# Additive attention pooling, masked item logits and a two-pass softmax

A Trainium2 kernel in raw Bass, and a series of changes to it. Each change is traced through the code, then its result is given.

The tensor engine forms all the queries and then keys for two rows per step; the scalar engine applies tanh and exponentials, the vector engine weighs the tanh values by `ve` and pools the rows into `ctx_now`, and Pool copies each body of four steps into `ctx_t` and `denom`. In the early bodies Pool also scatters `MASKED` into the zeroed DRAM tensor `mask_bias`, one column of offsets at a time. The second phase multiplies the concatenated features by the item matrix in chunks of 500 columns, in two halves of two row tiles; the vector engine adds the mask and takes each chunk's maximum, and the scalar engine writes exponentials to `probs`. Pool scales and stores the first half in groups of five chunks while the scalar engine refills `probs` with the second half, following `stored_a`. Each engine runs its own queue, and counted semaphores order all reads and writes across them.

## The inputs

The reference program's inputs, by name, type and shape:

~~~text
r_last_memory: float32 [512, 512]
r_all_memory: float32 [512, 200, 512]
r_mask: int32 [512, 50]
L0_rec_item_matrix_transpose: float32 [1024, 12500]
L0_rec_We: float32 [512, 512]
L0_rec_Ue: float32 [512, 512]
L0_rec_Ve: float32 [1, 512]
~~~

## The kernel

This version passes the check below.

~~~python
from contextlib import ExitStack
import numpy as np
import concourse.bass as bass
from concourse import mybir
ALU = mybir.AluOpType
ACT = mybir.ActivationFunctionType
AX_X = mybir.AxisListType.X
F32 = mybir.dt.float32
F32R = mybir.dt.float32r
BF16 = mybir.dt.bfloat16
I32 = mybir.dt.int32
U32 = mybir.dt.uint32
P = 128
MASKED = -1000000000.0
STEP_ROWS = 2
SLOTS = 4
CHUNK = 500
PIECE = 2
GROUP = 5
def wait(eng, sem, count):
    if not isinstance(count, int) or count > 0:
        eng.wait_ge(sem, count)
def attention_rank(nc, x_l, last_l, we_l, ue_l, ve_l, items_l, hist, out):
    STEPS, _, KT, COLS = x_l.shape
    S = COLS // STEP_ROWS
    B = last_l.shape[2]
    H = KT * P
    BODIES = STEPS // SLOTS
    BODY_ROWS = SLOTS * STEP_ROWS
    CHUNKS, PIECES = items_l.shape[0:2]
    ITEMS = CHUNKS * CHUNK
    HIST = hist.shape[1]
    ROW_TILES = B // P
    HALVES = 2
    RT = ROW_TILES // HALVES
    HALF = RT * P
    GROUPS = CHUNKS // GROUP
    CT = PIECES * PIECE
    COLUMNS = ROW_TILES * HIST
    SCATTER_BODIES = COLUMNS // SLOTS
    assert B == STEPS * STEP_ROWS == BODIES * BODY_ROWS and CHUNKS == GROUPS * GROUP
    assert CT == 2 * KT and SCATTER_BODIES * SLOTS == COLUMNS and SCATTER_BODIES < BODIES
    mask_bias = nc.dram_tensor("mask_bias", (B * ITEMS, 1), BF16, kind="Internal").ap()
    mask_rows = mask_bias.rearrange("(b i) o -> b (i o)", b=B)
    with ExitStack() as ctx:
        def sb(name, shape, dt):
            return ctx.enter_context(nc.sbuf_tensor(name, shape, dt))
        def sem(name):
            return ctx.enter_context(nc.semaphore(name))
        def shared(name, shape, dt):
            start = -(-nc.sbuf_base // 32) * 32
            tensor = sb(name, shape, dt)
            taken = [start]
            def under(name, shape, dt):
                at = taken[0]
                taken[0] = at + 4 * int(np.prod(shape[1:]))
                assert taken[0] <= start + 4 * int(np.prod(tensor.shape[1:]))
                return nc.alloc_sbuf_tensor_at(name, shape, dt, offset=at)
            return tensor, under
        we_at = -(-nc.sbuf_base // 32) * 32
        probs, under_probs = shared("probs", [P, RT, ITEMS], F32)
        th = [under_probs(f"th{s}", [P, KT, COLS], F32) for s in range(2)]
        we_raw = nc.alloc_sbuf_tensor_at("we_raw", [P, KT, H], F32, offset=we_at)
        x = [under_probs(f"x{s}", [P, KT, COLS], F32) for s in range(SLOTS)]
        x_hi = [under_probs(f"x_hi{s}", [P, KT, COLS], F32R) for s in range(2)]
        x_lo = [under_probs(f"x_lo{s}", [P, KT, COLS], F32R) for s in range(2)]
        ue_hi = under_probs("ue_hi", [P, KT, H], F32R)
        ue_lo = under_probs("ue_lo", [P, KT, H], F32R)
        q_t = under_probs("q_t", [P, KT, B], F32)
        weighted = under_probs("weighted", [P, 2, COLS], F32)
        weighted_hi = under_probs("weighted_hi", [P, 2, COLS], F32R)
        weighted_lo = under_probs("weighted_lo", [P, 2, COLS], F32R)
        ctx_t = sb("ctx_t", [P, KT, B], F32)
        denom = sb("denom", [P, B], F32)
        cat_hi = sb("cat_hi", [P, CT, B], F32R)
        cat_lo = sb("cat_lo", [P, CT, B], F32R)
        item = sb("item", [P, PIECES, PIECE, CHUNK], F32)
        item_hi, under_item_hi = shared("item_hi", [P, PIECES, PIECE, CHUNK], F32R)
        item_lo, under_item_lo = shared("item_lo", [P, PIECES, PIECE, CHUNK], F32R)
        last = under_item_hi("last", [P, KT, B], F32)
        ue_raw = under_item_lo("ue_raw", [P, KT, H], F32)
        masks = sb("masks", [P, RT, CHUNK], BF16)
        raw_logits = sb("raw_logits", [P, RT, CHUNK], F32)
        attn = sb("attn", [P, 2, COLS], F32)
        ones_f = sb("ones_f", [P, P], F32)
        ones = sb("ones", [P, P], F32R)
        ve = sb("ve", [P, KT], F32)
        q_now = sb("q_now", [P, KT, BODY_ROWS], F32)
        ctx_now = sb("ctx_now", [P, KT, BODY_ROWS], F32)
        denom_now = sb("denom_now", [P, BODY_ROWS], F32)
        neg_max = sb("neg_max", [P, 2, STEP_ROWS], F32)
        hist_i = under_item_lo("hist_i", [P, ROW_TILES, HIST], I32)
        hist_f = under_item_lo("hist_f", [P, ROW_TILES, HIST], F32)
        hist_t = under_item_lo("hist_t", [P, ROW_TILES, HIST], F32)
        row_base = under_item_lo("row_base", [P, ROW_TILES, HIST], F32)
        where = sb("where", [P, COLUMNS], U32)
        where_now = sb("where_now", [P, SLOTS], U32)
        where_body = sb("where_body", [P, SLOTS], U32)
        zero = sb("zero", [P, 1], U32)
        masked_const = sb("masked_const", [P, 1], BF16)
        chunk_neg_max = sb("chunk_neg_max", [P, HALVES, RT, CHUNKS], F32)
        chunk_sum = sb("chunk_sum", [P, HALVES, RT, CHUNKS], F32)
        chunk_factor = sb("chunk_factor", [P, HALVES, RT, CHUNKS], F32)
        chunk_scale = sb("chunk_scale", [P, HALVES, RT, CHUNKS], F32)
        row_neg_max = sb("row_neg_max", [P, HALVES, RT], F32)
        row_sum = sb("row_sum", [P, HALVES, RT], F32)
        row_rec = sb("row_rec", [P, HALVES, RT], F32)
        junk = sb("junk", [P, HALVES, RT, CHUNKS], F32)
        k_ps = ctx.enter_context(nc.psum_tensor("k_ps", [P, KT, 512], F32))
        score_ps = ctx.enter_context(nc.psum_tensor("score_ps", [P, 2, 512], F32))
        logit_ps = ctx.enter_context(nc.psum_tensor("logit_ps", [P, RT, 512], F32))
        we_loaded = sem("we_loaded")
        ue_loaded = sem("ue_loaded")
        ve_loaded = sem("ve_loaded")
        last_loaded = sem("last_loaded")
        hist_loaded = sem("hist_loaded")
        x_loaded = [sem(f"x_loaded{s}") for s in range(SLOTS)]
        ones_set = sem("ones_set")
        zeros_set = sem("zeros_set")
        mask_zeroed = sem("mask_zeroed")
        where_step = sem("where_step")
        where_copied = sem("where_copied")
        scattered = sem("scattered")
        mask_complete = sem("mask_complete")
        q_made = sem("q_made")
        q_copied = sem("q_copied")
        q_staged = sem("q_staged")
        ue_hi_made = sem("ue_hi_made")
        ue_lo_made = sem("ue_lo_made")
        x_hi_made = sem("x_hi_made")
        x_lo_made = sem("x_lo_made")
        keys_made = sem("keys_made")
        tanh_made = sem("tanh_made")
        weighted_made = sem("weighted_made")
        weighted_hi_made = sem("weighted_hi_made")
        weighted_lo_made = sem("weighted_lo_made")
        scores_made = sem("scores_made")
        neg_max_made = sem("neg_max_made")
        attn_made = sem("attn_made")
        ctx_made = sem("ctx_made")
        ctx_copied = sem("ctx_copied")
        denom_ready = sem("denom_ready")
        ctx_scaled = sem("ctx_scaled")
        cat_hi_made = sem("cat_hi_made")
        cat_lo_made = sem("cat_lo_made")
        item_loaded = [sem(f"item_loaded{p}") for p in range(PIECES)]
        item_hi_made = [sem(f"item_hi_made{p}") for p in range(PIECES)]
        item_lo_made = [sem(f"item_lo_made{p}") for p in range(PIECES)]
        mask_loaded = [sem(f"mask_loaded{r}") for r in range(RT)]
        logits_made = [sem(f"logits_made{r}") for r in range(RT)]
        item_used = [sem(f"item_used{p}") for p in range(PIECES - 1)] + [logits_made[RT - 1]]
        logits_out = [sem(f"logits_out{r}") for r in range(RT)]
        neg_made = [sem(f"neg_made{r}") for r in range(RT)]
        exp_made = [sem(f"exp_made{r}") for r in range(RT)]
        row_max_made = sem("row_max_made")
        factor_made = sem("factor_made")
        sum_made = sem("sum_made")
        rec_made = sem("rec_made")
        scale_made = sem("scale_made")
        scaled_pool = sem("scaled_pool")
        scaled_dve = sem("scaled_dve")
        scaled_act = sem("scaled_act")
        stored_a = sem("stored_a")
        stored_sp = sem("stored_sp")
        stored_act = sem("stored_act")
        out_halves = out.rearrange("(h r p) i -> h p r i", h=HALVES, r=RT)
        def rows_of(half, rt):
            return slice((half * RT + rt) * P, (half * RT + rt + 1) * P)
        block = ctx.enter_context(nc.Block())
        @block.sync
        def _(sp):
            sp.dma_start(x[0][:], x_l[0]).then_inc(x_loaded[0], 16)
            sp.dma_start(last[:], last_l).then_inc(last_loaded, 16)
            sp.dma_start(x[1][:], x_l[1]).then_inc(x_loaded[1], 16)
            sp.dma_start(hist_i[:], hist.rearrange("(r p) j -> p r j", p=P)).then_inc(hist_loaded, 16)
            for s in range(2, SLOTS):
                sp.dma_start(x[s][:], x_l[s]).then_inc(x_loaded[s], 16)
            sp.wait_ge(zeros_set, 1)
            zeros = item[:].rearrange("p a b c -> p (a b c)").bitcast(BF16)
            width = ITEMS // 2
            for r in range(ROW_TILES):
                for c in range(2):
                    sp.dma_start(mask_rows[r * P:(r + 1) * P, c * width:(c + 1) * width],
                                 zeros[:, 0:width]).then_inc(mask_zeroed, 16)
            with sp.Fori(1, BODIES) as i:
                for u in range(SLOTS):
                    sp.wait_ge(ctx_made, (i * SLOTS + (u + 1 - SLOTS)) * STEP_ROWS)
                    sp.dma_start(x[u][:], x_l[i * SLOTS + u]).then_inc(x_loaded[u], 16)
            sp.wait_ge(mask_zeroed, 16 * 2 * ROW_TILES)
            for pc in range(PIECES):
                sp.dma_start(item[:, pc], items_l[0, pc]).then_inc(item_loaded[pc], 16)
            for half in range(HALVES):
                with sp.Fori(1 if half == 0 else 0, CHUNKS) as c:
                    for pc in range(PIECES):
                        sp.wait_ge(item_hi_made[pc], c + half * CHUNKS)
                        sp.wait_ge(item_lo_made[pc], c + half * CHUNKS)
                        sp.dma_start(item[:, pc], items_l[c, pc]).then_inc(item_loaded[pc], 16)
            for g in range(GROUPS):
                sp.wait_ge(scaled_dve, g + 1)
                cols = slice(g * GROUP * CHUNK, (g + 1) * GROUP * CHUNK)
                sp.dma_start(out[rows_of(HALVES - 1, 0), cols], probs[:, 0, cols]).then_inc(stored_sp, 16)
            sp.wait_ge(stored_sp, 16 * GROUPS)
        @block.gpsimd
        def _(pool):
            nc.gpsimd.memset(item[:], 0.0).then_inc(zeros_set, 1)
            nc.gpsimd.memset(ones_f[:], 1.0).then_inc(ones_set, 1)
            nc.gpsimd.memset(masked_const[:], MASKED).then_inc(where_step, 1)
            nc.gpsimd.memset(zero[:], 0).then_inc(where_step, 1)
            for r in range(ROW_TILES):
                nc.gpsimd.iota(row_base[:, r], pattern=[[0, HIST]], base=r * P * ITEMS,
                               channel_multiplier=ITEMS,
                               allow_small_or_imprecise_dtypes=True).then_inc(where_step, 1)
            done = [2 + ROW_TILES]
            def link(instruction):
                instruction.then_inc(where_step, 1)
                done[0] += 1
                pool.wait_ge(where_step, done[0])
            outside = float(B * ITEMS + 1)
            pool.wait_ge(hist_loaded, 16)
            link(nc.gpsimd.tensor_scalar(hist_t[:], hist_i[:], 0.0, float(ITEMS), ALU.is_lt, ALU.mult))
            link(nc.gpsimd.tensor_copy(hist_f[:], hist_i[:]))
            link(nc.gpsimd.tensor_tensor(hist_f[:], hist_f[:], hist_t[:], ALU.add))
            link(nc.gpsimd.tensor_scalar(hist_t[:], hist_f[:], 0.0, None, ALU.is_ge))
            link(nc.gpsimd.tensor_tensor(row_base[:], row_base[:], hist_f[:], ALU.add))
            link(nc.gpsimd.tensor_scalar(hist_f[:], hist_f[:], float(ITEMS), None, ALU.is_lt))
            link(nc.gpsimd.tensor_tensor(hist_t[:], hist_t[:], hist_f[:], ALU.mult))
            link(nc.gpsimd.tensor_scalar(row_base[:], row_base[:], -outside, None, ALU.add))
            link(nc.gpsimd.tensor_tensor(row_base[:], row_base[:], hist_t[:], ALU.mult))
            link(nc.gpsimd.tensor_scalar(where[:], row_base[:].rearrange("p r j -> p (r j)"),
                                         outside, None, ALU.add))
            def stage_q(i):
                rows = slice(i * BODY_ROWS, (i + 1) * BODY_ROWS) if isinstance(i, int) \
                    else bass.ds(i * BODY_ROWS, BODY_ROWS)
                nc.gpsimd.tensor_copy(q_now[:], q_t[:, :, rows]).then_inc(q_staged, 1)
            pool.wait_ge(q_copied, KT)
            stage_q(0)
            pool.wait_ge(mask_zeroed, 16 * 2 * ROW_TILES)
            def copies(i, last_body=False):
                if not last_body:
                    pool.wait_ge(tanh_made, (i + 1) * (SLOTS * KT))
                    stage_q(i + 1)
                pool.wait_ge(ctx_made, (i + 1) * (SLOTS * STEP_ROWS))
                rows = bass.ds(i * BODY_ROWS, BODY_ROWS)
                nc.gpsimd.tensor_copy(ctx_t[:, :, rows], ctx_now[:])
                nc.gpsimd.tensor_copy(denom[:, rows], denom_now[:]).then_inc(ctx_copied, 1)
            last_place = nc.gpsimd.to_reg(B * ITEMS - 1)
            with pool.Fori(0, SCATTER_BODIES) as i:
                nc.gpsimd.tensor_copy(where_body[:], where[:, bass.ds(i * SLOTS, SLOTS)]).then_inc(where_copied, 1)
                pool.wait_ge(where_copied, 1)
                for s in range(SLOTS):
                    nc.gpsimd.tensor_tensor(where_now[:, s:s + 1], where_body[:, s:s + 1], zero[:],
                                            ALU.add).then_inc(where_copied, 1)
                    pool.wait_ge(where_copied, 2 + s)
                    nc.gpsimd.indirect_dma_start(
                        out=mask_bias, out_offset=bass.IndirectOffsetOnAxis(ap=where_now[:, s:s + 1], axis=0),
                        in_=masked_const[:], in_offset=None,
                        bounds_check=last_place, oob_is_err=False).then_inc(scattered, 16)
                    pool.wait_ge(scattered, i * (16 * SLOTS) + 16 * (s + 1))
                copies(i)
                pool.sem_clear(where_copied)
            pool.sem_inc(mask_complete, 1)
            with pool.Fori(SCATTER_BODIES, BODIES - 1) as i:
                copies(i)
            copies(BODIES - 1, last_body=True)
            pool.wait_ge(scale_made, RT)
            for g in range(GROUPS):
                for r in range(RT):
                    p = probs[:, r].rearrange("p (c i) -> p c i", i=CHUNK)[:, g * GROUP:(g + 1) * GROUP]
                    scale = chunk_scale[:, 0, r, g * GROUP:(g + 1) * GROUP]
                    nc.gpsimd.tensor_tensor(p, p, scale.unsqueeze(2).to_broadcast([P, GROUP, CHUNK]),
                                            ALU.mult).then_inc(scaled_pool, 1)
                pool.wait_ge(scaled_pool, RT * (g + 1))
                wait(pool, stored_a, 16 * g)
                cols = slice(g * GROUP * CHUNK, (g + 1) * GROUP * CHUNK)
                pool.dma_start(out_halves[0, :, :, cols], probs[:, :, cols]).then_inc(stored_a, 16)
            pool.wait_ge(stored_a, 16 * GROUPS)
        @block.scalar
        def _(act):
            act.dma_start(ue_raw[:], ue_l).then_inc(ue_loaded, 16)
            act.dma_start(we_raw[:], we_l).then_inc(we_loaded, 16)
            act.dma_start(ve[:], ve_l).then_inc(ve_loaded, 16)
            act.wait_ge(ones_set, 1)
            nc.scalar.activation(ones[:], ones_f[:], ACT.Copy).then_inc(ones_set, 1)
            def split_x(i, u):
                act.wait_ge(x_loaded[u % SLOTS], (i + 1) * 16)
                wait(act, keys_made, (i * SLOTS + (u - 1)) * KT)
                nc.scalar.activation(x_hi[u % 2][:], x[u % SLOTS][:], ACT.Copy).then_inc(x_hi_made, 1)
            def split_weighted(i, u):
                act.wait_ge(weighted_made, (i * SLOTS + u) * KT)
                wait(act, scores_made, i * SLOTS + (u - 2))
                nc.scalar.activation(weighted_hi[:, (u - 1) % 2], weighted[:, (u - 1) % 2],
                                     ACT.Copy).then_inc(weighted_hi_made, 1)
            def attention(i, u):
                act.wait_ge(neg_max_made, i * SLOTS + u)
                wait(act, ctx_made, (i * SLOTS + (u - 2)) * STEP_ROWS)
                if u == 1:
                    wait(act, ctx_copied, i)
                for g in range(STEP_ROWS):
                    cols = slice(g * S, (g + 1) * S)
                    row = (u - 1) % SLOTS * STEP_ROWS + g
                    nc.scalar.activation(attn[:, (u - 1) % 2, cols], score_ps[:, (u - 1) % 2, cols], ACT.Exp,
                                         bias=neg_max[:, (u - 1) % 2, g:g + 1],
                                         accum_out=denom_now[:, row:row + 1]).then_inc(attn_made, 1)
            def tanh(i, u, m):
                act.wait_ge(keys_made, (i * SLOTS + u) * KT + (m + 1))
                wait(act, weighted_made, (i * SLOTS + (u - 2)) * KT + (m + 1))
                for g in range(STEP_ROWS):
                    cols = slice(g * S, (g + 1) * S)
                    row = u * STEP_ROWS + g
                    made = nc.scalar.activation(th[u % 2][:, m, cols], k_ps[:, m, cols], ACT.Tanh,
                                                bias=q_now[:, m, row:row + 1])
                made.then_inc(tanh_made, 1)
            def step(i, u, first=False, final=False):
                if not first:
                    split_weighted(i, u)
                if not final:
                    split_x(i + (u + 1) // SLOTS, (u + 1) % SLOTS)
                if u == 0:
                    act.wait_ge(q_staged, i + 1)
                tanh(i, u, 0)
                tanh(i, u, 1)
                if not first:
                    attention(i, u)
                for m in range(2, KT):
                    tanh(i, u, m)
            split_x(0, 0)
            act.wait_ge(ue_loaded, 16)
            for m in range(KT):
                nc.scalar.activation(ue_hi[:, m], ue_raw[:, m], ACT.Copy).then_inc(ue_hi_made, 1)
            for u in range(SLOTS):
                step(0, u, first=(u == 0))
                if u == 1:
                    act.wait_ge(last_loaded, 16)
                    nc.scalar.activation(cat_hi[:, 0:KT], last[:], ACT.Copy).then_inc(cat_hi_made, 1)
            with act.Fori(1, BODIES - 1) as i:
                for u in range(SLOTS):
                    step(i, u)
            for u in range(SLOTS):
                step(BODIES - 1, u, final=(u == SLOTS - 1))
            split_weighted(BODIES, 0)
            def load_mask(half, rt, c):
                act.dma_start(masks[:, rt], mask_rows[rows_of(half, rt), bass.ds(c * CHUNK, CHUNK)]) \
                   .then_inc(mask_loaded[rt], 16)
            def split_item(n, pc):
                act.wait_ge(item_loaded[pc], (n + 1) * 16)
                wait(act, item_used[pc], n)
                nc.scalar.activation(item_hi[:, pc], item[:, pc], ACT.Copy).then_inc(item_hi_made[pc], 1)
            def exponentiate(half, rt, c, next_mask=True):
                act.wait_ge(neg_made[rt], c + (half * CHUNKS + 1))
                nc.scalar.activation(probs[:, rt, bass.ds(c * CHUNK, CHUNK)], raw_logits[:, rt], ACT.Exp,
                                     bias=chunk_neg_max[:, half, rt, bass.ds(c, 1)],
                                     accum_out=chunk_sum[:, half, rt, bass.ds(c, 1)]).then_inc(exp_made[rt], 1)
                if next_mask:
                    load_mask(half, rt, c + 1)
            for pc in range(PIECES):
                split_item(0, pc)
            act.wait_ge(mask_complete, 1)
            for rt in range(RT):
                load_mask(0, rt, 0)
            attention(BODIES, 0)
            for half in range(HALVES):
                act.wait_ge(ctx_scaled, half + 1)
                cols = slice(half * HALF, (half + 1) * HALF)
                nc.scalar.activation(cat_hi[:, KT:CT, cols], ctx_t[:, :, cols], ACT.Copy).then_inc(cat_hi_made, 1)
            def chunk(half, c, last_of_half=False, last_of_all=False):
                n = c + half * CHUNKS
                if not last_of_all:
                    split_item(n + 1, 0)
                    split_item(n + 1, 1)
                exponentiate(half, 0, c, not last_of_half)
                if not last_of_all:
                    split_item(n + 1, 2)
                exponentiate(half, 1, c, not last_of_half)
                if not last_of_all:
                    split_item(n + 1, 3)
            def factors(half):
                act.wait_ge(row_max_made, half + 1)
                for rt in range(RT):
                    nc.scalar.activation(chunk_factor[:, half, rt], chunk_neg_max[:, half, rt], ACT.Exp,
                                         scale=-1.0, bias=row_neg_max[:, half, rt:rt + 1]).then_inc(factor_made, 1)
            with act.Fori(0, CHUNKS - 1) as c:
                chunk(0, c)
            chunk(0, CHUNKS - 1, last_of_half=True)
            for rt in range(RT):
                load_mask(1, rt, 0)
            factors(0)
            with act.Fori(0, GROUPS - 1) as g:
                act.wait_ge(stored_a, g * 16 + 16)
                for c in range(GROUP):
                    chunk(1, g * GROUP + c)
            act.wait_ge(stored_a, GROUPS * 16)
            for c in range(CHUNKS - GROUP, CHUNKS):
                chunk(1, c, last_of_half=(c == CHUNKS - 1), last_of_all=(c == CHUNKS - 1))
            factors(1)
            act.wait_ge(scale_made, RT * HALVES)
            for g in range(GROUPS):
                for c in range(g * GROUP, (g + 1) * GROUP):
                    p = probs[:, 1, c * CHUNK:(c + 1) * CHUNK]
                    scaled = nc.scalar.activation(p, p, ACT.Copy, scale=chunk_scale[:, 1, 1, c:c + 1])
                scaled.then_inc(scaled_act, 1)
                act.wait_ge(scaled_act, g + 1)
                cols = slice(g * GROUP * CHUNK, (g + 1) * GROUP * CHUNK)
                act.dma_start(out[rows_of(1, 1), cols], probs[:, 1, cols]).then_inc(stored_act, 16)
            act.wait_ge(stored_act, 16 * GROUPS)
        @block.vector
        def _(dve):
            def split_x(i, u):
                dve.wait_ge(x_hi_made, i * SLOTS + (u + 1))
                nc.vector.tensor_tensor(x_lo[u % 2][:], x[u % SLOTS][:], x_hi[u % 2][:].bitcast(F32),
                                        ALU.subtract).then_inc(x_lo_made, 1)
            def split_weighted(i, u):
                dve.wait_ge(weighted_hi_made, i * SLOTS + u)
                nc.vector.tensor_tensor(weighted_lo[:, (u - 1) % 2], weighted[:, (u - 1) % 2],
                                        weighted_hi[:, (u - 1) % 2].bitcast(F32),
                                        ALU.subtract).then_inc(weighted_lo_made, 1)
            def weigh(i, u, m):
                dve.wait_ge(tanh_made, (i * SLOTS + u) * KT + (m + 1))
                w = weighted[:, u % 2]
                if m == 0:
                    made = nc.vector.tensor_scalar(w, th[u % 2][:, m], ve[:, m:m + 1], None, ALU.mult)
                else:
                    dve.wait_ge(weighted_made, (i * SLOTS + u) * KT + m)
                    made = nc.vector.scalar_tensor_tensor(w, th[u % 2][:, m], ve[:, m:m + 1], w,
                                                          ALU.mult, ALU.add)
                made.then_inc(weighted_made, 1)
            def maximum(i, u):
                dve.wait_ge(scores_made, i * SLOTS + u)
                s = score_ps[:, (u - 1) % 2, 0:COLS].rearrange("p (g s) -> p g s", g=STEP_ROWS)
                wait(dve, attn_made, (i * SLOTS + (u - 2)) * STEP_ROWS)
                nc.vector.tensor_reduce(neg_max[:, (u - 1) % 2], s, AX_X, ALU.max,
                                        negate=True).then_inc(neg_max_made, 1)
            def pool_memory(i, u, g):
                dve.wait_ge(attn_made, (i * SLOTS + (u - 1)) * STEP_ROWS + (g + 1))
                if u == 1 and g == 0:
                    wait(dve, ctx_copied, i)
                cols = slice(g * S, (g + 1) * S)
                row = (u - 1) % SLOTS * STEP_ROWS + g
                for k in range(KT):
                    xs = x[(u - 1) % SLOTS][:, k, cols]
                    made = nc.vector.tensor_tensor_reduce(xs, xs, attn[:, (u - 1) % 2, cols], 1.0, 0.0, ALU.mult,
                                                          ALU.add, ctx_now[:, k, row:row + 1])
                made.then_inc(ctx_made, 1)
            def step(i, u, first=False, final=False):
                if not first:
                    split_weighted(i, u)
                if not final:
                    split_x(i + (u + 1) // SLOTS, (u + 1) % SLOTS)
                weigh(i, u, 0)
                if not first:
                    maximum(i, u)
                weigh(i, u, 1)
                weigh(i, u, 2)
                if not first:
                    pool_memory(i, u, 0)
                weigh(i, u, 3)
                if not first:
                    pool_memory(i, u, 1)
            split_x(0, 0)
            dve.wait_ge(ue_loaded, 16)
            for m in range(KT):
                dve.wait_ge(ue_hi_made, m + 1)
                nc.vector.tensor_tensor(ue_lo[:, m], ue_raw[:, m], ue_hi[:, m].bitcast(F32),
                                        ALU.subtract).then_inc(ue_lo_made, 1)
            for m in range(KT):
                dve.wait_ge(q_made, m + 1)
                nc.vector.tensor_copy(q_t[:, m], k_ps[:, m]).then_inc(q_copied, 1)
            dve.wait_ge(ve_loaded, 16)
            for u in range(SLOTS):
                step(0, u, first=(u == 0))
                if u == 1:
                    dve.wait_ge(cat_hi_made, 1)
                    nc.vector.tensor_tensor(cat_lo[:, 0:KT], last[:], cat_hi[:, 0:KT].bitcast(F32),
                                            ALU.subtract).then_inc(cat_lo_made, 1)
            with dve.Fori(1, BODIES - 1) as i:
                for u in range(SLOTS):
                    step(i, u)
            for u in range(SLOTS):
                step(BODIES - 1, u, final=(u == SLOTS - 1))
            split_weighted(BODIES, 0)
            def split_item(n, pc):
                dve.wait_ge(item_hi_made[pc], n + 1)
                nc.vector.tensor_tensor(item_lo[:, pc], item[:, pc], item_hi[:, pc].bitcast(F32),
                                        ALU.subtract).then_inc(item_lo_made[pc], 1)
            def take_logits(half, rt, c):
                n = c + half * CHUNKS
                dve.wait_ge(logits_made[rt], n + 1)
                dve.wait_ge(mask_loaded[rt], n * 16 + 16)
                wait(dve, exp_made[rt], n)
                nc.vector.tensor_tensor(raw_logits[:, rt], masks[:, rt], logit_ps[:, rt, 0:CHUNK],
                                        ALU.add).then_inc(logits_out[rt], 1)
                dve.wait_ge(logits_out[rt], n + 1)
                nc.vector.tensor_reduce(chunk_neg_max[:, half, rt, bass.ds(c, 1)], raw_logits[:, rt], AX_X,
                                        ALU.max, negate=True).then_inc(neg_made[rt], 1)
            def normalise(half):
                rows = slice(half * HALF, (half + 1) * HALF)
                c = ctx_t[:, :, rows]
                nc.vector.tensor_tensor(c, c, denom[:, rows].unsqueeze(1).to_broadcast([P, KT, HALF]),
                                        ALU.mult).then_inc(ctx_scaled, 1)
            def split_ctx(half):
                rows = slice(half * HALF, (half + 1) * HALF)
                dve.wait_ge(cat_hi_made, half + 2)
                nc.vector.tensor_tensor(cat_lo[:, KT:CT, rows], ctx_t[:, :, rows],
                                        cat_hi[:, KT:CT, rows].bitcast(F32), ALU.subtract).then_inc(cat_lo_made, 1)
            for pc in range(PIECES):
                split_item(0, pc)
            maximum(BODIES, 0)
            for g in range(STEP_ROWS):
                pool_memory(BODIES, 0, g)
            dve.wait_ge(ctx_copied, BODIES)
            nc.vector.reciprocal(denom[:], denom[:]).then_inc(denom_ready, 1)
            dve.wait_ge(denom_ready, 1)
            for half in range(HALVES):
                normalise(half)
            for half in range(HALVES):
                split_ctx(half)
            def chunk(half, c, last_of_all=False):
                n = c + half * CHUNKS
                if not last_of_all:
                    split_item(n + 1, 0)
                    split_item(n + 1, 1)
                take_logits(half, 0, c)
                if not last_of_all:
                    split_item(n + 1, 2)
                take_logits(half, 1, c)
                if not last_of_all:
                    split_item(n + 1, 3)
            def scales(half):
                for rt in range(RT):
                    dve.wait_ge(neg_made[rt], (half + 1) * CHUNKS)
                nc.vector.tensor_reduce(row_neg_max[:, half], chunk_neg_max[:, half], AX_X,
                                        ALU.min).then_inc(row_max_made, 1)
                dve.wait_ge(factor_made, RT * (half + 1))
                for rt in range(RT):
                    dve.wait_ge(exp_made[rt], (half + 1) * CHUNKS)
                    nc.vector.tensor_tensor_reduce(junk[:, half, rt], chunk_factor[:, half, rt],
                                                   chunk_sum[:, half, rt], 1.0, 0.0, ALU.mult, ALU.add,
                                                   row_sum[:, half, rt:rt + 1]).then_inc(sum_made, 1)
                dve.wait_ge(sum_made, RT * (half + 1))
                nc.vector.reciprocal(row_rec[:, half], row_sum[:, half]).then_inc(rec_made, 1)
                dve.wait_ge(rec_made, half + 1)
                for rt in range(RT):
                    nc.vector.tensor_scalar(chunk_scale[:, half, rt], chunk_factor[:, half, rt],
                                            row_rec[:, half, rt:rt + 1], None, ALU.mult).then_inc(scale_made, 1)
            chunk(0, 0)
            with dve.Fori(1, CHUNKS) as c:
                chunk(0, c)
            scales(0)
            with dve.Fori(0, CHUNKS - 1) as c:
                chunk(1, c)
            chunk(1, CHUNKS - 1, last_of_all=True)
            scales(1)
            dve.wait_ge(scale_made, RT * HALVES)
            for g in range(GROUPS):
                for c in range(g * GROUP, (g + 1) * GROUP):
                    p = probs[:, 0, c * CHUNK:(c + 1) * CHUNK]
                    scaled = nc.vector.tensor_scalar(p, p, chunk_scale[:, 1, 0, c:c + 1], None, ALU.mult)
                scaled.then_inc(scaled_dve, 1)
        @block.tensor
        def _(pe):
            pe.wait_ge(we_loaded, 16)
            pe.wait_ge(last_loaded, 16)
            for m in range(KT):
                for k in range(KT):
                    made = nc.tensor.matmul(k_ps[:, m, :], we_raw[:, k, m * P:(m + 1) * P], last[:, k],
                                            start=(k == 0), stop=(k == KT - 1))
                made.then_inc(q_made, 1)
            def keys(i, u, m):
                if isinstance(i, int) and i == 0 and u == 0:
                    pe.wait_ge(q_copied, m + 1)
                wait(pe, tanh_made, (i * SLOTS + (u - 1)) * KT + (m + 1))
                hi, lo = x_hi[u % 2], x_lo[u % 2]
                for k in range(KT):
                    w = slice(m * P, (m + 1) * P)
                    for n, (weights, moving) in enumerate(((ue_hi, hi), (ue_hi, lo), (ue_lo, hi))):
                        made = nc.tensor.matmul(k_ps[:, m, 0:COLS], weights[:, k, w], moving[:, k],
                                                start=(k == 0 and n == 0), stop=(k == KT - 1 and n == 2))
                made.then_inc(keys_made, 1)
            def scores(i, u):
                pe.wait_ge(weighted_hi_made, i * SLOTS + u)
                pe.wait_ge(weighted_lo_made, i * SLOTS + u)
                wait(pe, attn_made, (i * SLOTS + (u - 2)) * STEP_ROWS)
                b = (u - 1) % 2
                nc.tensor.matmul(score_ps[:, b, 0:COLS], ones[:], weighted_hi[:, b], start=True, stop=False)
                nc.tensor.matmul(score_ps[:, b, 0:COLS], ones[:], weighted_lo[:, b], start=False,
                                 stop=True).then_inc(scores_made, 1)
            def step(i, u, first=False):
                pe.wait_ge(x_hi_made, i * SLOTS + (u + 1))
                pe.wait_ge(x_lo_made, i * SLOTS + (u + 1))
                keys(i, u, 0)
                keys(i, u, 1)
                if not first:
                    scores(i, u)
                keys(i, u, 2)
                keys(i, u, 3)
            pe.wait_ge(ones_set, 2)
            pe.wait_ge(ue_hi_made, KT)
            pe.wait_ge(ue_lo_made, KT)
            for u in range(SLOTS):
                step(0, u, first=(u == 0))
            with pe.Fori(1, BODIES) as i:
                for u in range(SLOTS):
                    step(i, u)
            scores(BODIES, 0)
            def products(half, c, pieces, rt, n):
                for pc in pieces:
                    for k in range(PIECE):
                        tile = pc * PIECE + k
                        w = slice((half * RT + rt) * P, (half * RT + rt + 1) * P)
                        for a, (weights, moving) in enumerate(((cat_hi, item_hi), (cat_hi, item_lo),
                                                               (cat_lo, item_hi))):
                            made = nc.tensor.matmul(logit_ps[:, rt, 0:CHUNK], weights[:, tile, w], moving[:, pc, k],
                                                    start=(tile == 0 and a == 0), stop=(tile == CT - 1 and a == 2))
                    if rt == RT - 1:
                        made.then_inc(item_used[pc], 1)
                return made
            def chunk(half, c, first=False):
                n = c + half * CHUNKS
                for part in range(2):
                    pieces = range(part * PIECES // 2, (part + 1) * PIECES // 2)
                    if first:
                        pe.wait_ge(cat_hi_made, 1 + part * HALVES)
                        pe.wait_ge(cat_lo_made, 1 + part * HALVES)
                    for pc in pieces:
                        pe.wait_ge(item_hi_made[pc], n + 1)
                        pe.wait_ge(item_lo_made[pc], n + 1)
                    for rt in range(RT):
                        if part == 0:
                            wait(pe, logits_out[rt], n)
                        made = products(half, c, pieces, rt, n)
                        if part == 1 and rt < RT - 1:
                            made.then_inc(logits_made[rt], 1)
            chunk(0, 0, first=True)
            with pe.Fori(1, CHUNKS) as c:
                chunk(0, c)
            with pe.Fori(0, CHUNKS) as c:
                chunk(1, c)
def kernel(r_last_memory, r_all_memory, r_mask, L0_rec_item_matrix_transpose, L0_rec_We, L0_rec_Ue, L0_rec_Ve):
    import concourse.bacc as bacc
    from concourse.bass_utils import run_bass_kernel_spmd
    B, S, H = r_all_memory.shape
    ITEMS = L0_rec_item_matrix_transpose.shape[1]
    KT = H // P
    chunks = ITEMS // CHUNK
    def features_first(w):
        return np.ascontiguousarray(np.asarray(w).reshape(-1, KT, P).transpose(2, 1, 0))
    x = np.asarray(r_all_memory).reshape(B // STEP_ROWS, STEP_ROWS * S, KT, P).transpose(0, 3, 2, 1)
    items = np.asarray(L0_rec_item_matrix_transpose).reshape(2, H, chunks, CHUNK)[::-1]
    items = items.reshape(2 * KT // PIECE, PIECE, P, chunks, CHUNK).transpose(3, 0, 2, 1, 4)
    arrays = {
        "x_l": np.ascontiguousarray(x),
        "last_l": features_first(r_last_memory),
        "we_l": features_first(L0_rec_We),
        "ue_l": features_first(L0_rec_Ue),
        "ve_l": features_first(L0_rec_Ve)[:, :, 0],
        "items_l": np.ascontiguousarray(items),
        "hist": np.ascontiguousarray(np.asarray(r_mask)),
    }
    nc = bacc.Bacc("TRN2", target_bir_lowering=False, num_devices=1)
    args = {name: nc.dram_tensor(name, a.shape, mybir.dt.from_np(a.dtype), kind="ExternalInput").ap()
            for name, a in arrays.items()}
    out = nc.dram_tensor("probs_out", (B, ITEMS), F32, kind="ExternalOutput").ap()
    attention_rank(nc, out=out, **args)
    result = run_bass_kernel_spmd(nc, [arrays], core_ids=[0])
    return result.results[0]["probs_out"]
~~~

## The check

Each version is built for the chip and then run in the instruction-level simulator with its race detector on. The run must end, and the outputs must be finite and agree with the reference within bounds. A version can fail by a data race (a PSUM bank conflict among them), a semaphore race, a deadlock, NaN or inf, wrong values, a read of memory that it has not written, or a refusal by the build. The simulator fills memory that was never written with NaN and refuses most reads of bytes that still belong to an earlier tile.

## Change 1, to the kernel above

~~~diff
--- before.py
+++ after.py
@@ -12,6 +12,7 @@
 U32 = mybir.dt.uint32
 P = 128
 MASKED = -1000000000.0
+LOWEST = -3.0e38
 STEP_ROWS = 2
 SLOTS = 4
 CHUNK = 500
@@ -95,9 +96,8 @@
         row_base = under_item_lo("row_base", [P, ROW_TILES, HIST], F32)
         where = sb("where", [P, COLUMNS], U32)
         where_now = sb("where_now", [P, SLOTS], U32)
-        where_body = sb("where_body", [P, SLOTS], U32)
-        zero = sb("zero", [P, 1], U32)
         masked_const = sb("masked_const", [P, 1], BF16)
+        logit_max = sb("logit_max", [P, RT], F32)
         chunk_neg_max = sb("chunk_neg_max", [P, HALVES, RT, CHUNKS], F32)
         chunk_sum = sb("chunk_sum", [P, HALVES, RT, CHUNKS], F32)
         chunk_factor = sb("chunk_factor", [P, HALVES, RT, CHUNKS], F32)
@@ -121,7 +121,6 @@
         where_step = sem("where_step")
         where_copied = sem("where_copied")
         scattered = sem("scattered")
-        mask_complete = sem("mask_complete")
         q_made = sem("q_made")
         q_copied = sem("q_copied")
         q_staged = sem("q_staged")
@@ -205,12 +204,11 @@
             nc.gpsimd.memset(item[:], 0.0).then_inc(zeros_set, 1)
             nc.gpsimd.memset(ones_f[:], 1.0).then_inc(ones_set, 1)
             nc.gpsimd.memset(masked_const[:], MASKED).then_inc(where_step, 1)
-            nc.gpsimd.memset(zero[:], 0).then_inc(where_step, 1)
             for r in range(ROW_TILES):
                 nc.gpsimd.iota(row_base[:, r], pattern=[[0, HIST]], base=r * P * ITEMS,
                                channel_multiplier=ITEMS,
                                allow_small_or_imprecise_dtypes=True).then_inc(where_step, 1)
-            done = [2 + ROW_TILES]
+            done = [1 + ROW_TILES]
             def link(instruction):
                 instruction.then_inc(where_step, 1)
                 done[0] += 1
@@ -245,20 +243,15 @@
                 nc.gpsimd.tensor_copy(denom[:, rows], denom_now[:]).then_inc(ctx_copied, 1)
             last_place = nc.gpsimd.to_reg(B * ITEMS - 1)
             with pool.Fori(0, SCATTER_BODIES) as i:
-                nc.gpsimd.tensor_copy(where_body[:], where[:, bass.ds(i * SLOTS, SLOTS)]).then_inc(where_copied, 1)
-                pool.wait_ge(where_copied, 1)
+                nc.gpsimd.tensor_copy(where_now[:], where[:, bass.ds(i * SLOTS, SLOTS)]).then_inc(where_copied, 1)
+                pool.wait_ge(where_copied, i + 1)
                 for s in range(SLOTS):
-                    nc.gpsimd.tensor_tensor(where_now[:, s:s + 1], where_body[:, s:s + 1], zero[:],
-                                            ALU.add).then_inc(where_copied, 1)
-                    pool.wait_ge(where_copied, 2 + s)
                     nc.gpsimd.indirect_dma_start(
                         out=mask_bias, out_offset=bass.IndirectOffsetOnAxis(ap=where_now[:, s:s + 1], axis=0),
                         in_=masked_const[:], in_offset=None,
                         bounds_check=last_place, oob_is_err=False).then_inc(scattered, 16)
                     pool.wait_ge(scattered, i * (16 * SLOTS) + 16 * (s + 1))
                 copies(i)
-                pool.sem_clear(where_copied)
-            pool.sem_inc(mask_complete, 1)
             with pool.Fori(SCATTER_BODIES, BODIES - 1) as i:
                 copies(i)
             copies(BODIES - 1, last_body=True)
@@ -354,7 +347,7 @@
                     load_mask(half, rt, c + 1)
             for pc in range(PIECES):
                 split_item(0, pc)
-            act.wait_ge(mask_complete, 1)
+            act.wait_ge(scattered, 16 * COLUMNS)
             for rt in range(RT):
                 load_mask(0, rt, 0)
             attention(BODIES, 0)
@@ -486,11 +479,13 @@
                 dve.wait_ge(logits_made[rt], n + 1)
                 dve.wait_ge(mask_loaded[rt], n * 16 + 16)
                 wait(dve, exp_made[rt], n)
-                nc.vector.tensor_tensor(raw_logits[:, rt], masks[:, rt], logit_ps[:, rt, 0:CHUNK],
-                                        ALU.add).then_inc(logits_out[rt], 1)
+                dve.wait_ge(scattered, 16 * COLUMNS)
+                nc.vector.tensor_tensor_reduce(raw_logits[:, rt], masks[:, rt], logit_ps[:, rt, 0:CHUNK], 1.0,
+                                               LOWEST, ALU.add, ALU.max,
+                                               logit_max[:, rt:rt + 1]).then_inc(logits_out[rt], 1)
                 dve.wait_ge(logits_out[rt], n + 1)
-                nc.vector.tensor_reduce(chunk_neg_max[:, half, rt, bass.ds(c, 1)], raw_logits[:, rt], AX_X,
-                                        ALU.max, negate=True).then_inc(neg_made[rt], 1)
+                nc.vector.tensor_scalar(chunk_neg_max[:, half, rt, bass.ds(c, 1)], logit_max[:, rt:rt + 1], -1.0,
+                                        None, ALU.mult).then_inc(neg_made[rt], 1)
             def normalise(half):
                 rows = slice(half * HALF, (half + 1) * HALF)
                 c = ctx_t[:, :, rows]
@@ -541,8 +536,7 @@
                 for rt in range(RT):
                     nc.vector.tensor_scalar(chunk_scale[:, half, rt], chunk_factor[:, half, rt],
                                             row_rec[:, half, rt:rt + 1], None, ALU.mult).then_inc(scale_made, 1)
-            chunk(0, 0)
-            with dve.Fori(1, CHUNKS) as c:
+            with dve.Fori(0, CHUNKS) as c:
                 chunk(0, c)
             scales(0)
             with dve.Fori(0, CHUNKS - 1) as c:
~~~

The change copies scatter offsets straight into `where_now`, replaces `mask_complete` by waits on `scattered`, fuses the mask add with the maximum through `logit_max`, and rolls the first vector chunk into its loop. Two things are to be checked: whether `scattered` at `16 * COLUMNS` means every scatter has landed before `load_mask` reads, and whether `logit_max` holds the current chunk's maximum until `chunk_neg_max` is written.

Each pass of the scatter loop issues `SLOTS` = 4 scatters, each adding 16 to `scattered`, and after each one Pool waits for `i * (16 * SLOTS) + 16 * (s + 1)`. One scatter is outstanding at a time, and the loop ends at 64 * `SCATTER_BODIES`, which is `16 * COLUMNS`. That count needs the last scatter's full 16, so the wait before `load_mask` covers all of them. Nothing clears `where_copied` now; one copy per body takes it to `i + 1`, and the next copy into `where_now` follows the fourth scatter's wait.

`tensor_tensor_reduce` writes `logit_max[:, rt:rt + 1]` and raises `logits_out[rt]` to n + 1. The vector queue waits for that before `tensor_scalar` reads the column and raises `neg_made[rt]` to n + 1. The next overwrite of the column first waits for `exp_made[rt]` at n + 1, and `exponentiate` gives that only after `neg_made[rt]` at n + 1. Each `rt` has its own column, and `LOWEST` lies below every masked logit. In the rolled loop's first pass the `exp_made` count is a register holding 0, met at once.

Verdict: it passes the check.

Result: the version passed the check.

## Change 2, to the kernel above

~~~diff
--- before.py
+++ after.py
@@ -12,6 +12,7 @@
 U32 = mybir.dt.uint32
 P = 128
 MASKED = -1000000000.0
+LOWEST = -3.0e38
 STEP_ROWS = 2
 SLOTS = 4
 CHUNK = 500
@@ -270,7 +271,6 @@
                     nc.gpsimd.tensor_tensor(p, p, scale.unsqueeze(2).to_broadcast([P, GROUP, CHUNK]),
                                             ALU.mult).then_inc(scaled_pool, 1)
                 pool.wait_ge(scaled_pool, RT * (g + 1))
-                wait(pool, stored_a, 16 * g)
                 cols = slice(g * GROUP * CHUNK, (g + 1) * GROUP * CHUNK)
                 pool.dma_start(out_halves[0, :, :, cols], probs[:, :, cols]).then_inc(stored_a, 16)
             pool.wait_ge(stored_a, 16 * GROUPS)
~~~

The change adds an unused constant `LOWEST` and removes the Pool queue's wait on `stored_a` before each store of the first half after store 0. Two things are to be checked: whether each `stored_a` threshold in the scalar engine's loop still means that one particular group of `probs` has been stored, and whether each store still starts only after both of its `scaled_pool` multiplies have finished.

After `factors(0)` the scalar queue enters its loop at g = 0 and waits for `stored_a` at 16; it then runs `chunk(1, 0)`, whose `exponentiate` overwrites the first 500 columns of `probs`. Pool issues store 0 of columns 0 to 2499, multiplies group 1, and issues store 1. With `wait(pool, stored_a, 16 * g)` gone, no line holds store 1 until store 0 has landed, and both add to `stored_a`. The Trainium skill's page "DMA: Bandwidth & Descriptors" says that a Pool-issued DMA posts +1 from each of 16 engines independently, and that two transfers in flight can fill one count between them. Twelve from store 0 and four from store 1 make 16. The threshold therefore no longer names group 0.

Each group issues `RT` = 2 multiplies, and `pool.wait_ge(scaled_pool, RT * (g + 1))` asks for all 2(g + 1) issued so far, so every store does start after its own multiplies. `LOWEST` is read nowhere.

The wait at 16 can pass on store 1's increments, and the exponentials then overwrite columns that store 0 may still be reading.

Verdict: it fails with a semaphore race.

Result: the version failed with a semaphore race.

~~~text
SemaphoreRace: Pool (I-374) increments semaphore 170:stored_a from 16 to 32 and is not ordered after Activation (I-2799)'s wait for it >= 16, which can be met by Pool (I-370) (incremented it to 16) and also by this update: on hardware the wait may pass after either.
~~~

## Change 3, to the kernel above

~~~diff
--- before.py
+++ after.py
@@ -245,12 +245,9 @@
                 nc.gpsimd.tensor_copy(denom[:, rows], denom_now[:]).then_inc(ctx_copied, 1)
             last_place = nc.gpsimd.to_reg(B * ITEMS - 1)
             with pool.Fori(0, SCATTER_BODIES) as i:
-                nc.gpsimd.tensor_copy(where_body[:], where[:, bass.ds(i * SLOTS, SLOTS)]).then_inc(where_copied, 1)
+                nc.gpsimd.tensor_copy(where_now[:], where[:, bass.ds(i * SLOTS, SLOTS)]).then_inc(where_copied, 1)
                 pool.wait_ge(where_copied, 1)
                 for s in range(SLOTS):
-                    nc.gpsimd.tensor_tensor(where_now[:, s:s + 1], where_body[:, s:s + 1], zero[:],
-                                            ALU.add).then_inc(where_copied, 1)
-                    pool.wait_ge(where_copied, 2 + s)
                     nc.gpsimd.indirect_dma_start(
                         out=mask_bias, out_offset=bass.IndirectOffsetOnAxis(ap=where_now[:, s:s + 1], axis=0),
                         in_=masked_const[:], in_offset=None,
@@ -541,8 +538,7 @@
                 for rt in range(RT):
                     nc.vector.tensor_scalar(chunk_scale[:, half, rt], chunk_factor[:, half, rt],
                                             row_rec[:, half, rt:rt + 1], None, ALU.mult).then_inc(scale_made, 1)
-            chunk(0, 0)
-            with dve.Fori(1, CHUNKS) as c:
+            with dve.Fori(0, CHUNKS) as c:
                 chunk(0, c)
             scales(0)
             with dve.Fori(0, CHUNKS - 1) as c:
~~~

The change copies each body's offsets straight into `where_now`, dropping the `tensor_tensor` adds through `where_body`, and starts the vector engine's first-half chunk loop at zero. Two things are to be checked: whether `where_copied` at 1 orders the copy before all `SLOTS` scatters in every body, and whether the waits in `take_logits` and `split_item` have the right counts when the loop register is zero.

Each body now increments `where_copied` once, by the `tensor_copy` into all four columns of `where_now`. `pool.sem_clear(where_copied)` closes each body, so every body starts from 0, and `pool.wait_ge(where_copied, 1)` passes only when that body's copy has completed. All four `indirect_dma_start` calls stand behind that wait. The clear comes after the wait has seen the body's only increment, so no increment is lost. The next body's copy overwrites `where_now` only after the wait on `scattered` at `i * 64 + 64`, when all four scatters are complete.

At c = 0 the loop runs `chunk(0, c)` with n a register holding 0. `take_logits` asks `logits_made[rt]` for 1 and `mask_loaded[rt]` for 16, the first chunk's counts. `wait` does not skip a register, so it emits a wait for `exp_made[rt]` at 0, which is met at once; `raw_logits` has no earlier reader to protect. `split_item(n + 1, pc)` asks `item_hi_made[pc]` for 2, which the scalar engine's `split_item(1, pc)` gives. The loop makes `CHUNKS` passes, covering chunk 0 through the last.

Verdict: it passes the check.

Result: the version passed the check.

## Change 4, on top of change 3

~~~diff
--- before.py
+++ after.py
@@ -246,7 +246,7 @@
             last_place = nc.gpsimd.to_reg(B * ITEMS - 1)
             with pool.Fori(0, SCATTER_BODIES) as i:
                 nc.gpsimd.tensor_copy(where_now[:], where[:, bass.ds(i * SLOTS, SLOTS)]).then_inc(where_copied, 1)
-                pool.wait_ge(where_copied, 1)
+                pool.wait_ge(where_copied, i + 1)
                 for s in range(SLOTS):
                     nc.gpsimd.indirect_dma_start(
                         out=mask_bias, out_offset=bass.IndirectOffsetOnAxis(ap=where_now[:, s:s + 1], axis=0),
~~~

The change makes the scatter loop's wait on `where_copied` ask for `i + 1` instead of 1. Two things are to be checked: whether `where_copied` can reach `i + 1` in every body given all that increments or clears it in the loop, and whether the copy into `where_now` is complete before the first `indirect_dma_start` reads its offsets.

In the version it starts from, the loop's only increment of `where_copied` is the `tensor_copy`, one per body, and `pool.sem_clear(where_copied)` ends each body. In body 0 the copy makes 1, the wait asks for 1, and the clear returns it to 0. In body 1 the copy makes 1 and the wait asks for 2. The next increment is body 2's copy, queued on Pool behind this very wait, so Pool stops for good.

The copy itself is ordered: in body 0 the wait at 1 holds the scatters behind it, and in body 1 no scatter is issued.

Pool never reaches `copies(1)`, so `stage_q(2)` is not issued and `q_staged` stays at 2. The scalar engine at body 2, u = 0 waits for 3, which leaves `tanh_made` at 2 * 16 = 32. The vector engine's `weigh(2, 0, 0)` and the tensor engine's `keys(2, 1, 0)` both wait for 33. The vector engine stops before `pool_memory(2, 0, 0)`, so `ctx_made` stays at 14 and the sync queue's reload of `x[3]` waits for 16. Every engine is parked behind Pool.

Verdict: it deadlocks.

Result: the version deadlocked.

~~~text
DeadlockException: Deadlock detected!
simulate(): machine quiescent with 30 timeline(s) still parked — deadlock:
  core 0 I-1475: parked on SemWait { wait: SyncWait { sync_type: semaphore, id: 124, ant_name: Some("tanh_made"), wait_mode: sem_ge_reg, wait_value: None, wait_reg: Some("DVE_tmp_1472") }, receive_overhead_ns: 7 }
  core 0 I-2309: parked on DeviceAcquire { device: Engine { engine: PE, component: WAIT_STAGE }, role: OTHER, parts: DeviceParts { mask: 65535, mode: 0 } }
  core 0 I-2309: parked on SemWait { wait: SyncWait { sync_type: semaphore, id: 124, ant_name: Some("tanh_made"), wait_mode: sem_ge_reg, wait_value: None, wait_reg: Some("PE_tmp_2306") }, receive_overhead_ns: 29 }
  core 0 I-2310: parked on DeviceAcquire { device: Engine { engine: PE, component: WAIT_STAGE }, role: OTHER, parts: DeviceParts { mask: 65535, mode: 0 } }
[cut]
~~~

## Change 5, on top of change 1

~~~diff
--- before.py
+++ after.py
@@ -263,7 +263,6 @@
                     nc.gpsimd.tensor_tensor(p, p, scale.unsqueeze(2).to_broadcast([P, GROUP, CHUNK]),
                                             ALU.mult).then_inc(scaled_pool, 1)
                 pool.wait_ge(scaled_pool, RT * (g + 1))
-                wait(pool, stored_a, 16 * g)
                 cols = slice(g * GROUP * CHUNK, (g + 1) * GROUP * CHUNK)
                 pool.dma_start(out_halves[0, :, :, cols], probs[:, :, cols]).then_inc(stored_a, 16)
             pool.wait_ge(stored_a, 16 * GROUPS)
~~~

The change removes the Pool queue's wait on `stored_a` between the grouped stores of the first half, leaving the final wait in place. Two things are to be checked: whether the `scaled_pool` wait alone orders each store after its multiplies, and whether `stored_a` at `g * 16 + 16` still proves that group `g` has left `probs` before `exponentiate` overwrites it.

For each g Pool issues `RT` = 2 multiplies, each adding 1 to `scaled_pool`, and then waits for `RT * (g + 1)`. By then exactly 2(g + 1) multiplies have been issued, so the count is met only when all of them have completed. Each store therefore starts after its own multiplies.

`stored_a` takes 16 from each store. After issuing store 0, Pool goes on to group 1's multiplies, waits for `scaled_pool` at 4 and issues store 1; no remaining line between them waits for store 0. Meanwhile the scalar queue, past `factors(0)`, stands at `act.wait_ge(stored_a, g * 16 + 16)` with g = 0. The Trainium skill's page "DMA: Bandwidth & Descriptors" describes the 16 as independent +1 writes by 16 engines, and warns that a later transfer's early increments can complete an earlier one's count on a shared semaphore. Ten from store 0 and six from store 1 reach 16 while six engines of store 0 may still be reading `probs`.

The scalar queue then runs `chunk(1, 0)`, and `exponentiate` overwrites columns 0 to 499 of group 0, possibly before they have left `probs`.

Verdict: it fails with a semaphore race.

Result: the version failed with a semaphore race.

~~~text
SemaphoreRace: Pool (I-363) increments semaphore 169:stored_a from 16 to 32 and is not ordered after Activation (I-2775)'s wait for it >= 16, which can be met by Pool (I-359) (incremented it to 16) and also by this update: on hardware the wait may pass after either.
~~~

## Change 6, on top of change 3

~~~diff
--- before.py
+++ after.py
@@ -95,8 +95,6 @@
         row_base = under_item_lo("row_base", [P, ROW_TILES, HIST], F32)
         where = sb("where", [P, COLUMNS], U32)
         where_now = sb("where_now", [P, SLOTS], U32)
-        where_body = sb("where_body", [P, SLOTS], U32)
-        zero = sb("zero", [P, 1], U32)
         masked_const = sb("masked_const", [P, 1], BF16)
         chunk_neg_max = sb("chunk_neg_max", [P, HALVES, RT, CHUNKS], F32)
         chunk_sum = sb("chunk_sum", [P, HALVES, RT, CHUNKS], F32)
@@ -205,12 +203,11 @@
             nc.gpsimd.memset(item[:], 0.0).then_inc(zeros_set, 1)
             nc.gpsimd.memset(ones_f[:], 1.0).then_inc(ones_set, 1)
             nc.gpsimd.memset(masked_const[:], MASKED).then_inc(where_step, 1)
-            nc.gpsimd.memset(zero[:], 0).then_inc(where_step, 1)
             for r in range(ROW_TILES):
                 nc.gpsimd.iota(row_base[:, r], pattern=[[0, HIST]], base=r * P * ITEMS,
                                channel_multiplier=ITEMS,
                                allow_small_or_imprecise_dtypes=True).then_inc(where_step, 1)
-            done = [2 + ROW_TILES]
+            done = [1 + ROW_TILES]
             def link(instruction):
                 instruction.then_inc(where_step, 1)
                 done[0] += 1
@@ -267,7 +264,6 @@
                     nc.gpsimd.tensor_tensor(p, p, scale.unsqueeze(2).to_broadcast([P, GROUP, CHUNK]),
                                             ALU.mult).then_inc(scaled_pool, 1)
                 pool.wait_ge(scaled_pool, RT * (g + 1))
-                wait(pool, stored_a, 16 * g)
                 cols = slice(g * GROUP * CHUNK, (g + 1) * GROUP * CHUNK)
                 pool.dma_start(out_halves[0, :, :, cols], probs[:, :, cols]).then_inc(stored_a, 16)
             pool.wait_ge(stored_a, 16 * GROUPS)
~~~

The change deletes `where_body`, `zero` and its memset, lowers the starting count in `done` to match, and removes the Pool queue's wait on `stored_a` between stores. Two things are to be checked: whether the `where_step` counts awaited by `link` equal the increments issued before them, and whether each intermediate `stored_a` count identifies the stored group when several stores may be in flight.

Ahead of the first `link`, Pool now issues the memset of `masked_const` and `ROW_TILES` = 4 iotas, each adding 1 to `where_step`: five increments, matching `done = [1 + ROW_TILES]`. The first `link` adds its own and waits for 6, so it covers all of them, and the tenth waits for 15. In the version it starts from, the offsets are copied straight into `where_now`, so `where_body` and `zero` have no reader left to miss them.

Pool's stores each add 16 to `stored_a`. Between store 0 and store 1 the only wait left is for `scaled_pool` at 4; the deleted line was the one that made it wait for store 0. The scalar queue's first threshold, `g * 16 + 16` at g = 0, is 16. By the Trainium skill's page "DMA: Bandwidth & Descriptors", 16 engines finish a transfer independently, each posting +1, so an intermediate count shared by two transfers in flight does not say whose bytes have landed. Nine from store 0 and seven from store 1 give 16.

The scalar engine then starts the second half's exponentials into group 0's columns of `probs` while store 0 may still be reading them.

Verdict: it fails with a semaphore race.

Result: the version failed with a semaphore race.

~~~text
SemaphoreRace: Pool (I-365) increments semaphore 170:stored_a from 16 to 32 and is not ordered after Activation (I-2772)'s wait for it >= 16, which can be met by Pool (I-361) (incremented it to 16) and also by this update: on hardware the wait may pass after either.
~~~
